# A change to a kernel

A Trainium2 kernel in raw Bass. Each change is traced through the code before it is run; then its result is given, and at the end why.

## The inputs

From the reference program:

~~~python
kernel_name = 'mk_seq_postln_d1_jaxref_r8_70a0e4'
~~~

The reference program's inputs, by name, type and shape:

~~~text
L0_attn_states: float32 [8, 256, 128]
L0_attn_Wq: float32 [128, 1024]
L0_attn_bq: float32 [1024]
L0_attn_Wk: float32 [128, 1024]
L0_attn_bk: float32 [1024]
L0_attn_Wv: float32 [128, 1024]
L0_attn_bv: float32 [1024]
L0_attn_Wo: float32 [1024, 128]
L0_attn_bo: float32 [128]
L0_ffn_centroids: float32 [8, 128]
L0_ffn_ln_g: float32 [8, 128]
L0_ffn_ln_b: float32 [8, 128]
L0_ffn_w1: float32 [8, 512, 128]
L0_ffn_b1: float32 [8, 512]
L0_ffn_w2: float32 [8, 128, 512]
L0_ffn_b2: float32 [8, 128]
~~~

## The kernel

This version passes the check below. Parts that the changes do not touch are left out, as marked.

~~~python
import math
from contextlib import ExitStack
import concourse.bass as bass
from concourse import mybir
from concourse.alu_op_type import AluOpType as ALU
ACT = mybir.ActivationFunctionType
AX = mybir.AxisListType
F32 = mybir.dt.float32
F32R = mybir.dt.float32r
BF16 = mybir.dt.bfloat16
F16 = mybir.dt.float16
I32 = mybir.dt.int32
U32 = mybir.dt.uint32
P = 128
EPS = 1e-5
BLOCK_TILES = 4
BLOCK = BLOCK_TILES * P
PAD_TILES = 8
ROW = P + 4
ALPHA, TOKEN, MEAN, RSTD = P, P + 1, P + 2, P + 3
LOADS = 12
RING = 4
PROB_FACTOR = 16.0
VALUE_FACTOR = 4096.0
def value_units(k):
    if k < 0:
        return (0, 1)
    if k < 5:
# ... lines 29 to 50 stand in the diff
    B, S, D = x.shape
    HD = Wq.shape[1]
    E, F, _ = w1.shape
    N = B * S
    DH = 64
    C = HD // P
    BLOCKS = N // BLOCK
    FK = F // P
    TILES = N // P + E - 1
    DV = DH + 1
    WBC = F + FK + 2
    SLOTS = E * N + PAD_TILES * P
    assert (S, D, DH * 2, C, BLOCK) == (2 * P, P, P, 8, 2 * S)
    slots = nc.dram_tensor("slots", [SLOTS, ROW], F32, kind="Internal").ap()
    x_rows = x.rearrange("b s d -> (b s) d")
    out_rows = out.rearrange("b s d -> (b s) d")
    with ExitStack() as ctx:
        def sb(name, shape, dt=F32):
            return ctx.enter_context(nc.sbuf_tensor(name, shape, dt))
        def sem(name):
            return ctx.enter_context(nc.semaphore(name))
        ps_scores = ctx.enter_context(nc.psum_tensor("ps_scores", [P, 3, 512], F32))
# ... lines 73 to 81 stand in the diff
        region = sb("region", [P, E])
        expert_ids = sb("expert_ids", [P, E])
        thresholds = sb("thresholds", [P, 16])
        upto = sb("upto", [P, E, E])
        tile_ids = sb("tile_ids", [P, TILES])
        fill = sb("fill", [P, ROW])
# ... lines 88 to 91 left out
        x_all = sb("x_all", [P, N // P, D])
        xT_hi = sb("xT_hi", [P, 2, BLOCK], F32R)
        xT_lo = sb("xT_lo", [P, 2, BLOCK], F32R)
# ... lines 95 to 108 left out
        aT = sb("aT", [P, BLOCK])
        bv_row = sb("bv_row", [1, HD])
        y = sb("y", [P, BLOCK_TILES, D])
        stats = sb("stats", [P, BLOCK_TILES, 6])
        mv = sb("mv", [P, BLOCK_TILES, 2])
        var_eps = sb("var_eps", [P, BLOCK_TILES, 1])
        minus_half = sb("minus_half", [P, BLOCK_TILES, 1])
        rstd = sb("rstd", [P, BLOCK_TILES, 1])
        pay = sb("pay", [P, BLOCK_TILES, ROW])
        x1T = sb("x1T", [P, BLOCK])
        cenT = sb("cenT", [P, E])
        aff = sb("aff", [P, BLOCK_TILES, E])
# ... lines 121 to 125 left out
        chosen = sb("chosen", [P, BLOCK_TILES, E], BF16)
        seen = sb("seen", [P, E], BF16)
        block_sum = sb("block_sum", [P, E, 1])
        slot8 = sb("slot8", [P, BLOCK_TILES, E])
        slot8c = sb("slot8c", [P, BLOCK_TILES, E])
        slot_f = sb("slot_f", [P, BLOCK_TILES, 1])
        slot_i = sb("slot_i", [P, BLOCK_TILES], U32)
# ... lines 133 to 174 left out
        x_loaded = [sem(f"x_loaded{n}") for n in range(2)]
# ... lines 176 to 182 left out
        small_turned = sem("small_turned")
        small_ready = sem("small_ready")
# ... lines 185 to 192 left out
        work_filled = [sem(f"work_filled{b}") for b in range(WORK_BANKS)]
        work_drained = [sem(f"work_drained{b}") for b in range(WORK_BANKS)]
# ... lines 195 to 197 left out
        probs_masked = sem("probs_masked")
        p_hi_ready = sem("p_hi_ready")
        probs_ready = sem("probs_ready")
# ... lines 201 to 206 stand in the diff
        var_ready = sem("var_ready")
        rstd_ready = sem("rstd_ready")
# ... lines 209 to 215 stand in the diff
        seen_ready = sem("seen_ready")
        slot_ready = sem("slot_ready")
        scatter_begun = sem("scatter_begun")
        scattered = sem("scattered")
# ... lines 220 to 233 left out
        f_filled = sem("f_filled")
        f_drained = sem("f_drained")
        fin_ready = sem("fin_ready")
# ... lines 237 to 242 stand in the diff
            return at % WORK_BANKS, at // WORK_BANKS + 1
        def wait(eng, s, value):
            if value > 0:
                eng.wait_ge(s, value)
# ... lines 247 to 254 left out
        HALF = HD // 2
        block = ctx.enter_context(nc.Block())
        @block.sync
        def _(sp):
            x_tiles = x_rows.rearrange("(t p) d -> p t d", p=P)
            sp.dma_start(x_all[:, 0:BLOCK_TILES, :], x_tiles[:, 0:BLOCK_TILES, :]).then_inc(x_loaded[0], 16)
            for h in range(2):
                for n, w in enumerate((Wq, Wk, Wv)):
                    at = n * HD + h * HALF
# ... lines 264 to 304 left out
        def _(pool):
            count = [0]
            def link(ins):
                count[0] += 1
                ins.then_inc(pool_step, 1)
                pool.wait_ge(pool_step, count[0])
            pool.memset(small_rows[:], 0.0).then_inc(memset_done, 1)
            link(pool.memset(ident[:], 0.0))
            pool.affine_select(out=ident[:], in_=ident[:], compare_op=ALU.not_equal, fill=1.0, base=0,
                               pattern=[[-1, P]], channel_multiplier=1).then_inc(ident_ready, 1)
            pool.memset(bv_parts[:].bitcast(F32), 0.0).then_inc(bv_cleared, 1)
            link(pool.memset(fill[:], 0.0))
            link(pool.iota(fill[:].bitcast(I32)[:, TOKEN:TOKEN + 1], pattern=[[0, 1]], base=N, channel_multiplier=1))
            pool.nop().then_inc(consts_ready, 1)
# ... lines 319 to 327 stand in the diff
            pool.iota(tile_ids[:], pattern=[[1, TILES]], base=0, channel_multiplier=0, allow_small_or_imprecise_dtypes=True)
            pool.iota(token_f[:], pattern=[[P, BLOCK_TILES]], base=0, channel_multiplier=1, allow_small_or_imprecise_dtypes=True)
            link(pool.memset(upto[:], 1.0))
            link(pool.affine_select(out=upto[:], in_=upto[:], compare_op=ALU.is_ge, fill=0.0, base=0,
                                    pattern=[[1, E], [-1, E]], channel_multiplier=0))
            link(pool.memset(v_hi[:, :, :, DH:DV], VALUE_FACTOR))
            link(pool.memset(log_factor[:], math.log(PROB_FACTOR)))
            link(pool.memset(pay[:], 0.0))
            link(pool.memset(minus_half[:], -0.5))
            link(pool.memset(eps[:], EPS))
            link(pool.memset(ones_rows[:].bitcast(F32), 1.0))
            pool.nop().then_inc(consts_ready, 1)
            def mask(g, par):
# ... lines 341 to 374 stand in the diff
                    ap=xg.bitcast(U32)[:, j % LOADS, TOKEN:TOKEN + 1], axis=0), fin[:, j % RING, :], None,
                    bounds_check=N - 1, oob_is_err=False).then_inc(stored[j % LOADS], 16)
            for q in range(LOADS):
                pool.wait_ge(stored[q], 16 * len(range(q, TILES, LOADS)))
        @block.scalar
        def _(act):
            def tanh_qk(g):
                for kind, dst, base in (("q", qT, BQ), ("k", kT, BK)):
                    b, n = work(kind, g)
                    act.wait_ge(work_filled[b], n)
                    act.activation(dst[:, g % 2, :], ps_work[:, b, :], ACT.Tanh,
                                   bias=small[:, base + g % 8:base + g % 8 + 1]).then_inc(work_drained[b], 1)
            def tanh_v(m):
                b, n = work("v", m)
                act.wait_ge(work_filled[b], n)
                wait(act, v_split, m - 1)
                act.activation(v32[:, m % 2, :], ps_work[:, b, :], ACT.Tanh).then_inc(work_drained[b], 1)
# ... lines 392 to 397 left out
            def high_probs(g):
                for part, cols in enumerate((slice(0, 2 * BLOCK), slice(2 * BLOCK, 3 * BLOCK))):
                    act.wait_ge(probs_masked, 2 * g + part + 1)
                    act.copy(p_hi[:, g % 2, cols], probs[:, g % 2, cols]).then_inc(p_hi_ready, 1)
            def high_ctx(g):
                b, n = work("ctxT", g)
                act.wait_ge(work_filled[b], n)
                act.copy(cT_hi[:, g % 2, :], ps_work[:, b, :]).then_inc(cT_hi_ready, 1)
            def tanh_out(b):
                act.wait_ge(proj_filled, b + 1)
                act.activation(aT[:], ps_proj[:], ACT.Tanh, bias=small[:, BO:BO + 1]).then_inc(proj_drained, 1)
            def copy_x1T(blk):
                b, n = work("x1T", blk)
                act.wait_ge(work_filled[b], n)
                act.copy(x1T[:], ps_work[:, b, :]).then_inc(work_drained[b], 1)
            def exp_gate(blk):
                act.wait_ge(top_ready, blk + 1)
                act.activation(exp_neg[:], top[:, :, 0:1], ACT.Exp, scale=-1.0).then_inc(expneg_ready, 1)
            def high_weights(n, h):
                at = n * HD + h * HALF
                act.wait_ge(wqkv_loaded[n][h], 16)
                act.copy(w_hi[n][:, h * HALF:(h + 1) * HALF], stage[:, at:at + HALF]).then_inc(w_hi_ready[n][h], 1)
# ... lines 420 to 422 left out
            for row, n, src in ((BO, 1, bo.rearrange("(c p) -> c p", p=P)), (B1, E * FK, b1.rearrange("e (k p) -> (e k) p", p=P)),
                                (LG, E, ln_g), (LB, E, ln_b), (CEN, E, cen)):
                act.dma_start(small_rows[row:row + n, :], src).then_inc(small_loaded, 16)
            high_weights(0, 0)
            high_weights(1, 0)
            act.wait_ge(small_turned, 1)
            act.copy(small[:, 0:2 * C], ps_ctx[:, 0, 0:2 * C]).then_inc(small_ready, 1)
            high_weights(2, 0)
            act.wait_ge(small_ready, 1)
            tanh_qk(0)
            act.wait_ge(consts_ready, 2)
            for m in value_units(-1):
                tanh_v(m)
            high_weights(2, 1)
            act.wait_ge(small_turned, 2)
            act.copy(small[:, 2 * C:SMALL], ps_ctx[:, 1, 2 * C:SMALL]).then_inc(small_ready, 1)
# ... lines 439 to 467 stand in the diff
                act.wait_ge(turned, n + 1)
                dst = wbv[:, n, 0:F] if n < E else w2T[:, (n - E) * F:(n - E + 1) * F]
                act.copy(dst, ps_scores[:, n % 3, :]).then_inc(turn_drained, 1)
            for n in range(5):
                drain_turned(n)
            tanh_out(BLOCKS - 1)
# ... lines 474 to 484 left out
            def twice(j):
                act.wait_ge(slots_loaded[j % LOADS], 16 * (j // LOADS + 1))
                act.mul(xx[:, j % RING, :], xg[:, j % LOADS, 0:D], 2.0).then_inc(twice_ready, 1)
# ... lines 488 to 497 left out
        def _(dve):
            links = [0]
            def link(ins):
                links[0] += 1
                ins.then_inc(dve_step, 1)
                dve.wait_ge(dve_step, links[0])
            def low_weights(n, h):
                at = n * HD + h * HALF
                dve.wait_ge(w_hi_ready[n][h], 1)
                dve.tensor_tensor(w_lo[n][:, h * HALF:(h + 1) * HALF], stage[:, at:at + HALF],
                                  w_hi[n][:, h * HALF:(h + 1) * HALF],
                                  ALU.subtract).then_inc((wq_split, wk_split, wv_split)[n], 1)
            def split_bv(h):
                cols = slice(h * HALF, (h + 1) * HALF)
# ... lines 512 to 523 stand in the diff
                link(dve.reciprocal(rden[:], c[:, :, :, DH:DV]))
                dve.tensor_tensor(ctxn[:, g % 2].rearrange("p t h d -> p h t d"), c[:, :, :, 0:DH],
                                  rden[:].broadcast_to([P, 2, BLOCK_TILES, DH]), ALU.mult).then_inc(ctx_normed, 1)
            def low_probs(g, part):
                cols = (slice(0, 2 * BLOCK), slice(2 * BLOCK, 3 * BLOCK))[part]
                dve.wait_ge(p_hi_ready, 2 * g + part + 1)
                dve.tensor_tensor(p_lo[:, g % 2, cols], probs[:, g % 2, cols], p_hi[:, g % 2, cols],
                                  ALU.subtract).then_inc(probs_ready, 1)
            def split_v(m):
                b, n = work("v", m)
                t, heads = m % 4, slice(m % 8 // 4 * C, (m % 8 // 4 + 1) * C)
                dve.wait_ge(work_drained[b], n)
                src, hi = v32[:, m % 2, :].rearrange("p (h d) -> p h d", d=DH), v_hi[:, t, heads, 0:DH]
                link(dve.tensor_scalar(hi, src, VALUE_FACTOR, None, ALU.mult))
                dve.scalar_tensor_tensor(out=v_lo[:, t, heads, :], in0=src, scalar=VALUE_FACTOR, in1=hi,
                                         op0=ALU.mult, op1=ALU.subtract).then_inc(v_split, 1)
            def low_ctx(g):
                b, n = work("ctxT", g)
# ... lines 542 to 563 stand in the diff
                for t in range(BLOCK_TILES):
                    last = dve.tensor_scalar(pay[:, t, 0:D], y[:, t, :], mv[:, t, 0:1], rstd[:, t, :],
                                             ALU.subtract, ALU.mult)
                last.then_inc(x1_ready, 1)
            def inner_stats(blk):
                dve.wait_ge(x1_ready, blk + 1)
                for t in range(BLOCK_TILES):
                    last = dve.bn_stats(stats[:, t, :], pay[:, t, 0:D])
                link(last)
                for t in range(BLOCK_TILES):
                    last = dve.bn_aggr(mv[:, t, :], stats[:, t, :])
# ... lines 575 to 586 stand in the diff
                dve.wait_ge(top_ready, blk + 1)
                for t in range(BLOCK_TILES):
                    last = dve.max_index(top_at[:, t, :], top[:, t, :], aff[:, t, :])
                link(last)
# ... lines 591 to 610 stand in the diff
                dve.tensor_scalar(token_f[:], token_f[:], float(BLOCK), None, ALU.add)
                if blk < BLOCKS - 1:
# ... lines 613 to 619 stand in the diff
            dve.wait_ge(bv_loaded, 16)
            split_bv(0)
            low_weights(2, 0)
            split_bv(1)
            for m in value_units(-1):
                split_v(m)
            low_weights(2, 1)
# ... lines 627 to 672 stand in the diff
            dve.tensor_copy(wbv[:, :, F + FK + 1:F + FK + 2], small[:, LB:LB + E].unsqueeze(2))
# ... lines 674 to 679 stand in the diff
            b, n = work("count", 0)
            dve.wait_ge(work_filled[b], n)
            link(dve.tensor_copy(n_e[:], ps_work[:, b, 0:E]))
            link(dve.tensor_tensor(over[:], n_e[:].unsqueeze(2).broadcast_to([P, E, 16]),
                                   thresholds[:].unsqueeze(1).broadcast_to([P, E, 16]), ALU.is_gt))
            link(dve.tensor_reduce(tiles_e[:].unsqueeze(2), over[:], AX.X, ALU.add))
# ... lines 686 to 697 left out
            dve.sem_inc(table_ready, 1)
# ... lines 699 to 745 left out
        def _(pe):
            def fill_work(kind, n):
                b, n = work(kind, n)
                wait(pe, work_drained[b], n - 1)
                return b
            def drained(kind, n):
                b, n = work(kind, n)
                pe.wait_ge(work_drained[b], n)
            def transposes(b, tiles):
                for t in range(BLOCK_TILES):
                    last = pe.transpose(ps_work[:, b, t * P:(t + 1) * P], tiles[t], ident[:])
                last.then_inc(work_filled[b], 1)
            def product3(o, lhs, rhs, start=True, stop=True):
# ... lines 759 to 773 stand in the diff
                    b = fill_work(kind, g)
                    cols = slice(i * P, (i + 1) * P)
                    product3(ps_work[:, b, :], (w_hi[w][:, cols], w_lo[w][:, cols]),
                             (xT_hi[:, blk % 2, :], xT_lo[:, blk % 2, :])).then_inc(work_filled[b], 1)
            def project_v(m):
                blk, t, half = m // 8, m % 4, m % 8 // 4
                if m in (0, 4):
                    pe.wait_ge(wv_split, 1 + half)
                    pe.wait_ge(bv_split, 1 + half)
# ... lines 783 to 789 stand in the diff
                product3(ps_work[:, b, :], (xT_hi[:, blk % 2, toks], xT_lo[:, blk % 2, toks]),
                         (w_hi[2][:, cols], w_lo[2][:, cols]), start=False).then_inc(work_filled[b], 1)
            def scores(g):
                drained("k", g)
                par = g % 2
                def second_tile(hh, bb):
                    rows, o, at = slice(hh * DH, (hh + 1) * DH), bb * S + P, hh * S + bb * P
# ... lines 797 to 811 left out
            def contexts(g):
                pair, par = g % 8, g % 2
# ... lines 814 to 819 stand in the diff
                        first, second = hh * BLOCK + bb * S, 2 * BLOCK + hh * S + bb * P
                        for qt, kt, at in ((0, 0, first), (1, 0, first + P), (1, 1, second)):
                            cols, tok = slice(at, at + P), 2 * bb + kt
                            o = ps_ctx[:, hh, (2 * bb + qt) * DV:(2 * bb + qt + 1) * DV]
                            pe.matmul(o, p_hi[:, par, cols], v_hi[:, tok, h, :], start=(kt == 0), stop=False)
# ... lines 825 to 830 stand in the diff
                b = fill_work("ctxT", g)
                transposes(b, [ctxn[:, g % 2, t].rearrange("p h d -> p (h d)") for t in range(BLOCK_TILES)])
            def project_out(g):
                blk, c = g // 8, g % 8
                if g == 0:
                    pe.wait_ge(wout_split, 1)
                if c == 0:
                    wait(pe, proj_drained, blk)
                drained("ctxT", g)
                cols = slice(c * P, (c + 1) * P)
                last = product3(ps_proj[:], (w_hi[3][:, cols], w_lo[3][:, cols]),
# ... lines 842 to 847 stand in the diff
                transposes(b, [aT[:, t * P:(t + 1) * P] for t in range(BLOCK_TILES)])
            def turn_x1(blk):
# ... lines 850 to 878 stand in the diff
            pe.wait_ge(small_loaded, 16 * N_SMALL)
            pe.transpose(ps_ctx[:, 1, 0:P], small_rows[:], ident[:]).then_inc(small_turned, 1)
            for m in value_units(-1):
# ... lines 882 to 912 stand in the diff
                    pe.wait_ge(turn_drained, n - 2)
                for k in range(FK):
                    src = w1n[:, n * FK + k, :] if n < E else w2n[:, n - E, k * P:(k + 1) * P]
# ... lines 916 to 926 stand in the diff
            project_out(GROUPS - 1)
            turn_weights(5)
            turn_attn(BLOCKS - 1)
            for n in range(6, 12):
# ... lines 931 to 940 stand in the diff
                last = pe.matmul(ps_work[:, b, 0:E], ones[:], chosen[:, t, :], start=False, stop=(t == BLOCK_TILES - 1))
            last.then_inc(work_filled[b], 1)
            def turn_n(j):
# ... lines 944 to 946 left out
                pe.transpose(ps_work[:, j % 2, 0:P], nrm[:, j % 2, :], ident[:]).then_inc(nT_filled, 1)
            def up(j):
# ... lines 949 to 951 left out
                for k in range(FK):
                    last = pe.matmul(ps_scores[:, j % 2, k * P:(k + 1) * P], wst[:, j % RING, k * P:(k + 1) * P],
                                     hin[:, j % 2, :], start=True, stop=True)
                last.then_inc(h_filled, 1)
            def down(j):
# ... lines 957 to 960 left out
                for k in range(FK):
                    last = pe.matmul(ps_down[j % 2], hT[:, j % 2, k * P:(k + 1) * P],
# ... lines 963 to 978 left out
def kernel(**inputs):
# ... lines 980 to 985 left out
    for name in _INS:
        a = _np.ascontiguousarray(inputs[name])
        arrays[f"in_{name}_dram"] = a
        args.append(nc.dram_tensor(f"in_{name}_dram", a.shape, _mybir.dt.from_np(a.dtype), kind="ExternalInput").ap())
    for i, (shape, dtype) in enumerate(_OUTS):
        dt = _mybir.dt.from_np(_np.dtype(dtype))
        args.append(nc.dram_tensor(f"out_{i}_dram", shape, dt, kind="ExternalOutput").ap())
# ... lines 993 to 996 left out
~~~

## The check

Each version is built for the chip and then run in the instruction-level simulator with its race detector on. The run must end, and the outputs must be finite and agree with the reference within bounds. A version can fail by a data race, a semaphore race, a deadlock, NaN or inf, wrong values, a read of memory that it has not written, or a refusal by the build. The simulator fills memory that was never written with NaN and refuses most reads of bytes that still belong to an earlier tile. The race detector takes semaphore waits and drains, with what follows from them, as order. Queue order serves between TensorE's matmuls and transposes, except in the row-tile case below; on another engine it does not order a compute instruction's write after an earlier compute instruction's read, whatever the distance. It also counts as data races, when nothing orders them, two engines on one PSUM bank and 32-partition quadrant, reads included; two matmuls from different row tiles of one tiling mode into one bank and quadrant; and two Pool instructions in which different Q7 cores both read or both write the same 16 partitions, the cores being counted from each operand's start partition. A wait on an engine's compute instruction covers its earlier compute instructions. Most reads of SBUF or PSUM bytes last written under another tensor's name are refused, padding included.

## Change 1, to the kernel above

~~~diff
--- before.py
+++ after.py
@@ -29,22 +29,27 @@
         return ((2, 3), (4,), (5,), (6,), (7, 8))[k]
     return (k + 4,)
 def bank_plan(groups):
-    blocks = groups // 8
-    plan = [("xT", 0), ("q", 0), ("k", 0)] + [("v", m) for m in value_units(-1)]
+    last = groups // 8 - 1
+    plan = [("q", 0), ("k", 0)] + [("v", m) for m in value_units(-1)]
     for k in range(groups):
-        i, s = k % 8, k // 8
+        if k + 1 < groups:
+            plan += [("q", k + 1), ("k", k + 1)]
         if k >= 2:
             plan.append(("ctxT", k - 2))
-        if k + 1 < groups:
-            plan += [("q", k + 1), ("k", k + 1)]
         plan += [("v", m) for m in value_units(k) if m < groups]
-        if i == 2 and s + 1 < blocks:
-            plan.append(("xT", s + 1))
-        if s >= 1:
-            plan += {3: [("attn", s - 1)], 5: [("x1T", s - 1)], 6: [("aff", s - 1)], 7: [("rank", s - 1)]}.get(i, [])
-    last = blocks - 1
-    return plan + [("ctxT", groups - 2), ("ctxT", groups - 1), ("attn", last), ("x1T", last), ("aff", last),
-                   ("rank", last), ("count", 0)]
+    return plan + [("ctxT", groups - 2), ("aff", last - 1), ("rank", last - 1), ("ctxT", groups - 1), ("attn", last),
+                   ("x1T", last), ("aff", last), ("rank", last), ("count", 0)]
+def slot_plan(blocks):
+    plan = {}
+    for b in range(blocks):
+        for h in range(2):
+            if b >= 1:
+                plan.setdefault(8 * (b - 1) + 1 + h, []).append(("xT", b, h))
+            plan.setdefault(8 * (b + 1) + 3 + h, []).append(("attn", b, h))
+            plan.setdefault(8 * (b + 1) + 6 + h, []).append(("x1T", b, h))
+        plan.setdefault(8 * (b + 2), []).append(("aff", b, None))
+        plan.setdefault(8 * (b + 2) + 1, []).append(("rank", b, None))
+    return {k: v for k, v in plan.items() if k < 8 * blocks}
 WORK_BANKS = 2
 WARM_MATMULS = 14
 def attention_moe(nc, x, Wq, bq, Wk, bk, Wv, bv, Wo, bo, cen, ln_g, ln_b, w1, b1, w2, b2, out):
@@ -73,9 +78,12 @@
         ps_ctx = ctx.enter_context(nc.psum_tensor("ps_ctx", [P, 2, 512], F32))
         ps_work = ctx.enter_context(nc.psum_tensor("ps_work", [P, WORK_BANKS, 512], F32))
         ps_proj = ctx.enter_context(nc.psum_tensor("ps_proj", [P, 512], F32))
+        EX = BLOCK_TILES * DV
+        beside = ps_ctx[:, :, EX:EX + P]
+        beside_aff = ps_ctx[:, 0, EX + P:EX + P + BLOCK_TILES * E]
+        beside_rank = ps_ctx[:, 1, EX + P:EX + P + BLOCK_TILES * E]
         ps_down = [ps_scores[:, 2, 0:D], ps_proj[:, 0:D]]
         ident = sb("ident", [P, P])
-        seen_keys = sb("seen_keys", [P, P])
         before = sb("before", [P, P], BF16)
         ones = sb("ones", [P, P], BF16)
         ones_rows = sb("ones_rows", [P, P], F32R)
@@ -201,6 +209,9 @@
         v_split = sem("v_split")
         ctx_ready = sem("ctx_ready")
         ctx_normed = sem("ctx_normed")
+        beside_drained = sem("beside_drained")
+        xT_split = sem("xT_split")
+        x1T_copied = sem("x1T_copied")
         cT_hi_ready = sem("cT_hi_ready")
         proj_filled = sem("proj_filled")
         proj_drained = sem("proj_drained")
@@ -209,7 +220,6 @@
         mvout_ready = sem("mvout_ready")
         sdout_ready = sem("sdout_ready")
         x1_ready = sem("x1_ready")
-        x1T_ready = sem("x1T_ready")
         top_ready = sem("top_ready")
         expneg_ready = sem("expneg_ready")
         chosen_ready = sem("chosen_ready")
@@ -237,6 +247,8 @@
         stored = [sem(f"stored{n}") for n in range(LOADS)]
         GROUPS = 8 * BLOCKS
         plan = bank_plan(GROUPS)
+        slots_of = slot_plan(BLOCKS)
+        slots_before = [sum(len(v) for at, v in slots_of.items() if at < k) for k in range(GROUPS + 1)]
         place_in_plan = {what: at for at, what in enumerate(plan)}
         def work(kind, n):
             at = place_in_plan[(kind, n)]
@@ -319,9 +331,6 @@
             link(pool.memset(ones[:], 1.0))
             link(pool.affine_select(out=before[:], in_=ones[:], compare_op=ALU.is_gt, fill=0.0, base=0,
                                     pattern=[[1, P]], channel_multiplier=-1))
-            link(pool.memset(seen_keys[:], 1.0))
-            link(pool.affine_select(out=seen_keys[:], in_=seen_keys[:], compare_op=ALU.is_ge, fill=0.0, base=0,
-                                    pattern=[[1, P]], channel_multiplier=-1))
             pool.iota(region[:], pattern=[[N, E]], base=0, channel_multiplier=0, allow_small_or_imprecise_dtypes=True)
             pool.iota(expert_ids[:], pattern=[[1, E]], base=0, channel_multiplier=0, allow_small_or_imprecise_dtypes=True)
             pool.iota(thresholds[:], pattern=[[P, 16]], base=0, channel_multiplier=0, allow_small_or_imprecise_dtypes=True)
@@ -341,34 +350,34 @@
                 for part, (start, end, step) in enumerate(((0, 2 * BLOCK, S), (2 * BLOCK, 3 * BLOCK, P))):
                     pool.wait_ge(exp_done, 2 * g + part + 1)
                     v = probs[:, par, start:end].rearrange("p (n q) -> p n q", q=step)[:, :, 0:P]
-                    pool.tensor_tensor(v, v, seen_keys[:].unsqueeze(1).broadcast_to([P, 4, P]),
-                                       ALU.mult).then_inc(probs_masked, 1)
+                    pool.affine_select(out=v, in_=v, compare_op=ALU.is_ge, fill=0.0, base=0,
+                                       pattern=[[0, 4], [1, P]], channel_multiplier=-1).then_inc(probs_masked, 1)
             def root(b, inner):
                 pool.wait_ge(var_ready, 2 * b + inner + 1)
                 pool.tensor_tensor(pay[:, :, RSTD:RSTD + 1] if inner else rstd[:], var_eps[:], minus_half[:],
                                    ALU.pow).then_inc(rstd_ready, 1)
-            def scatter(b):
-                if b == 0:
+            def scatter(b, t):
+                if b == 0 and t == 0:
                     pool.wait_ge(slots_filled, 64)
                 pool.wait_ge(slot_ready, b + 1)
-                pool.sem_inc(scatter_begun, 1)
-                for t in range(BLOCK_TILES):
-                    pool.indirect_dma_start(slots, bass.IndirectOffsetOnAxis(ap=slot_i[:, t:t + 1], axis=0),
-                                            pay[:, t, :], None, bounds_check=SLOTS - 1,
-                                            oob_is_err=False).then_inc(scattered, 16)
+                pool.indirect_dma_start(slots, bass.IndirectOffsetOnAxis(ap=slot_i[:, t:t + 1], axis=0),
+                                        pay[:, t, :], None, bounds_check=SLOTS - 1,
+                                        oob_is_err=False).then_inc(scattered, 16)
             for k in range(GROUPS):
                 i, s = k % 8, k // 8
-                if i == 2 and s >= 2:
-                    scatter(s - 2)
                 mask(k, k % 2)
                 if s >= 1 and i == 4:
                     root(s - 1, 0)
-                if s >= 1 and i == 6:
+                if s >= 1 and i == 5:
                     root(s - 1, 1)
-            scatter(BLOCKS - 2)
+                if s >= 2 and 1 <= i <= 4:
+                    scatter(s - 2, i - 1)
+            for t in range(BLOCK_TILES):
+                scatter(BLOCKS - 2, t)
             root(BLOCKS - 1, 0)
             root(BLOCKS - 1, 1)
-            scatter(BLOCKS - 1)
+            for t in range(BLOCK_TILES):
+                scatter(BLOCKS - 1, t)
             for j in range(TILES):
                 pool.wait_ge(fin_ready, j + 1)
                 pool.indirect_dma_start(out_rows, bass.IndirectOffsetOnAxis(
@@ -439,29 +448,27 @@
             act.wait_ge(small_ready, 2)
             for k in range(GROUPS):
                 i, s = k % 8, k // 8
-                if k >= 2:
-                    high_ctx(k - 2)
+                if s >= 1 and i == 3:
+                    tanh_out(s - 1)
                 exp_scores(k)
-                if s >= 1 and i == 2:
-                    tanh_out(s - 1)
-                if s >= 1 and i == 6:
-                    copy_x1T(s - 1)
-                if s >= 2 and i == 0:
-                    exp_gate(s - 2)
                 if k + 1 < GROUPS:
                     tanh_qk(k + 1)
                 if k == 1:
                     act.wait_ge(wout_loaded, 16)
                     act.copy(w_hi[3][:], stage[:, 3 * HD:4 * HD]).then_inc(wout_hi_ready, 1)
+                if k >= 2:
+                    high_ctx(k - 2)
                 high_probs(k)
+                if s >= 2 and i == 1:
+                    exp_gate(s - 2)
                 for m in value_units(k):
                     if m < GROUPS:
                         tanh_v(m)
                 if k == 0:
                     high_weights(0, 1)
                     high_weights(1, 1)
+            high_ctx(GROUPS - 2)
             exp_gate(BLOCKS - 2)
-            high_ctx(GROUPS - 2)
             high_ctx(GROUPS - 1)
             wbv = wb[:].rearrange("p (e c) -> p e c", e=E)
             def drain_turned(n):
@@ -512,12 +519,19 @@
                 link(dve.tensor_copy(bv_parts[0:1, cols], bv_row[:, cols]))
                 dve.tensor_tensor(bv_parts[32:33, cols], bv_row[:, cols], bv_parts[0:1, cols],
                                   ALU.subtract).then_inc(bv_split, 1)
-            def split_xT(blk):
-                b, n = work("xT", blk)
-                dve.wait_ge(work_filled[b], n)
-                link(dve.tensor_copy(xT_hi[:, blk % 2, :], ps_work[:, b, :]))
-                dve.tensor_tensor(xT_lo[:, blk % 2, :], ps_work[:, b, :], xT_hi[:, blk % 2, :],
-                                  ALU.subtract).then_inc(work_drained[b], 1)
+            def split_xT(blk, src, cols):
+                link(dve.tensor_copy(xT_hi[:, blk % 2, cols], src))
+                return dve.tensor_tensor(xT_lo[:, blk % 2, cols], src, xT_hi[:, blk % 2, cols], ALU.subtract)
+            def split_first_xT():
+                dve.wait_ge(small_turned, 1)
+                split_xT(0, ps_proj[:], slice(0, BLOCK)).then_inc(xT_split, 2)
+            def split_xT_beside(blk, h):
+                src = beside
+                hi, lo = (w[:, blk % 2, h * 2 * P:(h + 1) * 2 * P].rearrange("p (a c) -> p a c", a=2)
+                          for w in (xT_hi, xT_lo))
+                link(dve.tensor_copy(hi, src))
+                dve.tensor_tensor(lo, src, hi, ALU.subtract).then_inc(beside_drained, 1)
+                dve.sem_inc(xT_split, 1)
             def normalise(g):
                 dve.wait_ge(ctx_ready, g + 1)
                 c = ps_ctx[:, :, 0:BLOCK_TILES * DV].rearrange("p h (t e) -> p h t e", e=DV)
@@ -542,22 +556,31 @@
                 dve.wait_ge(cT_hi_ready, g + 1)
                 dve.tensor_tensor(cT_lo[:, g % 2, :], ps_work[:, b, :], cT_hi[:, g % 2, :],
                                   ALU.subtract).then_inc(work_drained[b], 1)
+            def stats_of(tiles):
+                for t in tiles:
+                    last = dve.bn_stats(stats[:, t, :], y[:, t, :])
+                return last
+            def moments():
+                for t in range(BLOCK_TILES):
+                    last = dve.bn_aggr(mv[:, t, :], stats[:, t, :])
+                link(last)
+                dve.tensor_scalar(var_eps[:], mv[:, :, 1:2], EPS, None, ALU.add).then_inc(var_ready, 1)
+            def residual_beside(blk, h):
+                at = blk * BLOCK_TILES + 2 * h
+                link(dve.tensor_tensor(y[:, 2 * h:2 * h + 2, :], beside, x_all[:, at:at + 2, :], ALU.add))
+                dve.sem_inc(beside_drained, 1)
+                link(stats_of((2 * h, 2 * h + 1)))
+                if h == 1:
+                    moments()
             def residual_1(blk):
                 b, n = work("attn", blk)
                 dve.wait_ge(work_filled[b], n)
-                if blk == 1:
-                    dve.wait_ge(x_loaded[1], 16)
                 dve.tensor_tensor(y[:].rearrange("p t d -> p (t d)"), ps_work[:, b, :],
                                   x_all[:, blk * BLOCK_TILES:(blk + 1) * BLOCK_TILES, :].rearrange("p t d -> p (t d)"),
                                   ALU.add).then_inc(work_drained[b], 1)
                 dve.wait_ge(work_drained[b], n)
-                for t in range(BLOCK_TILES):
-                    last = dve.bn_stats(stats[:, t, :], y[:, t, :])
-                link(last)
-                for t in range(BLOCK_TILES):
-                    last = dve.bn_aggr(mv[:, t, :], stats[:, t, :])
-                link(last)
-                dve.tensor_scalar(var_eps[:], mv[:, :, 1:2], EPS, None, ALU.add).then_inc(var_ready, 1)
+                link(stats_of(range(BLOCK_TILES)))
+                moments()
             def layer_norm_1(blk):
                 dve.wait_ge(rstd_ready, 2 * blk + 1)
                 wait(dve, scattered, 16 * BLOCK_TILES * blk)
@@ -575,12 +598,20 @@
                 link(last)
                 dve.tensor_copy(pay[:, :, MEAN:MEAN + 1], mv[:, :, 0:1])
                 dve.tensor_scalar(var_eps[:], mv[:, :, 1:2], EPS, None, ALU.add).then_inc(var_ready, 1)
-            def choose(blk):
+            def copy_x1T_beside(blk, h):
+                link(dve.tensor_copy(x1T[:, h * 2 * P:(h + 1) * 2 * P].rearrange("p (a c) -> p a c", a=2), beside))
+                dve.sem_inc(beside_drained, 1)
+                dve.sem_inc(x1T_copied, 1)
+            def take_aff_beside(blk):
+                link(dve.tensor_copy(aff[:].rearrange("p t e -> p (t e)"), beside_aff))
+                dve.sem_inc(beside_drained, 1)
+            def take_aff(blk):
                 b, n = work("aff", blk)
                 dve.wait_ge(work_filled[b], n)
                 dve.tensor_copy(aff[:].rearrange("p t e -> p (t e)"),
                                 ps_work[:, b, 0:BLOCK_TILES * E]).then_inc(work_drained[b], 1)
                 dve.wait_ge(work_drained[b], n)
+            def choose(blk):
                 for t in range(BLOCK_TILES):
                     last = dve.max(top[:, t, :], aff[:, t, :])
                 last.then_inc(top_ready, 1)
@@ -591,20 +622,23 @@
                 link(dve.tensor_copy(top_f[:], top_at[:, :, 0:1]))
                 dve.tensor_tensor(chosen[:], expert_ids[:].unsqueeze(1).broadcast_to([P, BLOCK_TILES, E]),
                                   top_f[:].broadcast_to([P, BLOCK_TILES, E]), ALU.is_equal).then_inc(chosen_ready, 1)
+            def add_region(src):
+                link(dve.tensor_tensor(slot8[:], src.rearrange("p (t e) -> p t e", e=E),
+                                       region[:].unsqueeze(1).broadcast_to([P, BLOCK_TILES, E]), ALU.add))
+            def take_ranks_beside(blk):
+                add_region(beside_rank)
+                dve.sem_inc(beside_drained, 1)
             def take_ranks(blk):
                 b, n = work("rank", blk)
                 dve.wait_ge(work_filled[b], n)
-                dve.tensor_tensor(slot8[:], ps_work[:, b, 0:BLOCK_TILES * E].rearrange("p (t e) -> p t e", e=E),
-                                  region[:].unsqueeze(1).broadcast_to([P, BLOCK_TILES, E]),
-                                  ALU.add).then_inc(work_drained[b], 1)
+                add_region(ps_work[:, b, 0:BLOCK_TILES * E])
+                dve.sem_inc(work_drained[b], 1)
             def place(blk):
                 dve.wait_ge(rstd_ready, 2 * blk + 2)
                 dve.wait_ge(expneg_ready, blk + 1)
                 link(dve.tensor_scalar(exp_one[:], exp_neg[:], 1.0, None, ALU.add))
                 dve.reciprocal(pay[:, :, ALPHA:ALPHA + 1], exp_one[:])
                 dve.tensor_copy(pay[:].bitcast(I32)[:, :, TOKEN:TOKEN + 1], token_f[:])
-                b, n = work("rank", blk)
-                dve.wait_ge(work_drained[b], n)
                 link(dve.tensor_tensor(slot8c[:], slot8[:], chosen[:], ALU.mult))
                 link(dve.tensor_reduce(slot_f[:], slot8c[:], AX.X, ALU.add))
                 dve.tensor_copy(slot_i[:].unsqueeze(2), slot_f[:]).then_inc(slot_ready, 1)
@@ -613,7 +647,7 @@
                     link(dve.tensor_reduce(block_sum[:], chosen[:].rearrange("p t e -> p e t"), AX.X, ALU.add))
                     dve.tensor_tensor(seen[:].unsqueeze(2), seen[:].unsqueeze(2), block_sum[:], ALU.add).then_inc(seen_ready, 1)
             dve.wait_ge(small_ready, 1)
-            split_xT(0)
+            split_first_xT()
             low_weights(0, 0)
             low_weights(1, 0)
             dve.wait_ge(bv_cleared, 1)
@@ -627,46 +661,52 @@
             dve.wait_ge(small_ready, 2)
             dve.tensor_copy(cenT[:], small[:, CEN:CEN + E])
             dve.memset(seen[:], 0.0).then_inc(seen_ready, 1)
+            def drain_beside(k):
+                for kind, b, h in slots_of.get(k, ()):
+                    if kind == "xT":
+                        split_xT_beside(b, h)
+                    elif kind == "attn":
+                        residual_beside(b, h)
+                    elif kind == "x1T":
+                        copy_x1T_beside(b, h)
+                    elif kind == "aff":
+                        take_aff_beside(b)
+                    else:
+                        take_ranks_beside(b)
+            dve.wait_ge(x_loaded[1], 16)
             for k in range(GROUPS):
                 i, s = k % 8, k // 8
                 if k >= 1:
-                    low_probs(k - 1, 0)
+                    normalise(k - 1)
+                    drain_beside(k)
                 if k >= 2:
                     low_ctx(k - 2)
-                if k >= 1:
-                    low_probs(k - 1, 1)
-                    for m in value_units(k - 1):
-                        if m < GROUPS:
-                            split_v(m)
-                if k == 1:
+                low_probs(k, 0)
+                low_probs(k, 1)
+                for m in value_units(k):
+                    if m < GROUPS:
+                        split_v(m)
+                if k == 0:
                     low_weights(0, 1)
                     low_weights(1, 1)
-                if k == 2:
+                if k == 1:
                     dve.wait_ge(wout_hi_ready, 1)
                     dve.tensor_tensor(w_lo[3][:], stage[:, 3 * HD:4 * HD], w_hi[3][:], ALU.subtract).then_inc(wout_split, 1)
-                if i == 3 and s + 1 < BLOCKS:
-                    split_xT(s + 1)
                 if s >= 1 and i == 4:
-                    residual_1(s - 1)
+                    layer_norm_1(s - 1)
                 if s >= 1 and i == 5:
-                    layer_norm_1(s - 1)
-                if s >= 1 and i == 6:
                     inner_stats(s - 1)
-                if s >= 1 and i == 7:
-                    choose(s - 1)
                 if s >= 2 and i == 0:
-                    take_ranks(s - 2)
+                    choose(s - 2)
                 if s >= 2 and i == 1:
                     place(s - 2)
-                if k >= 1:
-                    normalise(k - 1)
+            normalise(GROUPS - 1)
+            take_aff(BLOCKS - 2)
+            choose(BLOCKS - 2)
+            low_ctx(GROUPS - 2)
             take_ranks(BLOCKS - 2)
-            low_probs(GROUPS - 1, 0)
-            low_probs(GROUPS - 1, 1)
-            low_ctx(GROUPS - 2)
-            normalise(GROUPS - 1)
+            low_ctx(GROUPS - 1)
             place(BLOCKS - 2)
-            low_ctx(GROUPS - 1)
             wbv = wb[:].rearrange("p (e c) -> p e c", e=E)
             dve.tensor_copy(wbv[:, :, F:F + FK], small[:, B1:B1 + E * FK].rearrange("p (e k) -> p e k", e=E))
             dve.tensor_copy(wbv[:, :, F + FK:F + FK + 1], small[:, LG:LG + E].unsqueeze(2))
@@ -674,6 +714,7 @@
             residual_1(BLOCKS - 1)
             layer_norm_1(BLOCKS - 1)
             inner_stats(BLOCKS - 1)
+            take_aff(BLOCKS - 1)
             choose(BLOCKS - 1)
             take_ranks(BLOCKS - 1)
             place(BLOCKS - 1)
@@ -759,15 +800,14 @@
                 pe.matmul(o, lhs[0], rhs[0], start=start, stop=False)
                 pe.matmul(o, lhs[0], rhs[1], start=False, stop=False)
                 return pe.matmul(o, lhs[1], rhs[0], start=False, stop=stop)
-            def turn_x(blk):
-                if blk < 2:
-                    pe.wait_ge(x_loaded[blk], 16)
-                b = fill_work("xT", blk)
-                transposes(b, [x_all[:, blk * BLOCK_TILES + t, :] for t in range(BLOCK_TILES)])
+            def turn_first_x():
+                pe.wait_ge(x_loaded[0], 16)
+                for t in range(BLOCK_TILES):
+                    pe.transpose(ps_proj[:, t * P:(t + 1) * P], x_all[:, t, :], ident[:])
             def project_qk(g):
                 blk, i = g // 8, g % 8
                 if i == 0:
-                    drained("xT", blk)
+                    pe.wait_ge(xT_split, 2 * (blk + 1))
                 for w, kind in enumerate(("q", "k")):
                     if g in (0, 4):
                         pe.wait_ge((wq_split, wk_split)[w], 1 + g // 4)
@@ -783,7 +823,7 @@
                 if m == 0:
                     pe.wait_ge(consts_ready, 2)
                 if m % 8 == 0:
-                    drained("xT", blk)
+                    pe.wait_ge(xT_split, 2 * (blk + 1))
                 b = fill_work("v", m)
                 toks, cols = slice(t * P, (t + 1) * P), slice(half * 512, (half + 1) * 512)
                 pe.matmul(ps_work[:, b, :], ones_rows[:], bv_parts[:, cols], start=True, stop=False)
@@ -814,6 +854,8 @@
                 if pair % 4 == 0:
                     pe.wait_ge(v_split, g // 4 * 4 + 4)
                 pe.wait_ge(probs_ready, 2 * (g + 1))
+                wait(pe, beside_drained, slots_before[g + 1])
+                wait(pe, ctx_normed, g)
                 for bb in range(2):
                     for hh in range(2):
                         h = 2 * pair + hh
@@ -825,6 +867,8 @@
                             pe.matmul(o[:, 0:DH], p_hi[:, par, cols], v_lo[:, tok, h, :], start=False, stop=False)
                             last = pe.matmul(o, p_lo[:, par, cols], v_hi[:, tok, h, :], start=False,
                                              stop=(kt == qt))
+                for kind, b, h in slots_of.get(g + 1, ()):
+                    last = write_beside(kind, b, h)
                 last.then_inc(ctx_ready, 1)
             def turn_ctx(g):
                 pe.wait_ge(ctx_normed, g + 1)
@@ -842,6 +886,39 @@
                                 (cT_hi[:, g % 2, :], cT_lo[:, g % 2, :]), start=(c == 0), stop=(c == C - 1))
                 if c == C - 1:
                     last.then_inc(proj_filled, 1)
+            def two_beside(tiles):
+                for n, tile in enumerate(tiles):
+                    last = pe.transpose(beside[:, n, :], tile, ident[:])
+                return last
+            def write_beside(kind, blk, h):
+                if kind == "xT":
+                    if blk == 1 and h == 0:
+                        pe.wait_ge(x_loaded[1], 16)
+                    return two_beside([x_all[:, blk * BLOCK_TILES + 2 * h + n, :] for n in range(2)])
+                if kind == "attn":
+                    pe.wait_ge(proj_drained, blk + 1)
+                    return two_beside([aT[:, t * P:(t + 1) * P] for t in (2 * h, 2 * h + 1)])
+                if kind == "x1T":
+                    pe.wait_ge(x1_ready, blk + 1)
+                    return two_beside([pay[:, t, 0:D] for t in (2 * h, 2 * h + 1)])
+                if kind == "aff":
+                    pe.wait_ge(x1T_copied, 2 * (blk + 1))
+                    return affinities(beside_aff)
+                pe.wait_ge(chosen_ready, blk + 1)
+                pe.wait_ge(seen_ready, blk + 1)
+                return ranks(beside_rank)
+            def affinities(o):
+                for t in range(BLOCK_TILES):
+                    last = pe.matmul(o[:, t * E:(t + 1) * E], x1T[:, t * P:(t + 1) * P], cenT[:], start=True, stop=True)
+                return last
+            def ranks(o):
+                pe.matmul(o, before[:], chosen[:].rearrange("p t e -> p (t e)"), start=True, stop=False)
+                pe.matmul(o, ones[:], seen[:].unsqueeze(1).broadcast_to([P, BLOCK_TILES, E]), start=False, stop=False)
+                for t in range(BLOCK_TILES - 1):
+                    later = BLOCK_TILES - 1 - t
+                    last = pe.matmul(o[:, (t + 1) * E:], ones[:], chosen[:, t:t + 1, :].broadcast_to([P, later, E]),
+                                     start=False, stop=(later == 1))
+                return last
             def turn_attn(blk):
                 pe.wait_ge(proj_drained, blk + 1)
                 b = fill_work("attn", blk)
@@ -850,29 +927,22 @@
                 pe.wait_ge(x1_ready, blk + 1)
                 b = fill_work("x1T", blk)
                 transposes(b, [pay[:, t, 0:D] for t in range(BLOCK_TILES)])
-            def affinities(blk):
-                drained("x1T", blk)
+            def last_affinities(blk):
+                if blk == BLOCKS - 1:
+                    drained("x1T", blk)
+                else:
+                    pe.wait_ge(x1T_copied, 2 * (blk + 1))
                 b = fill_work("aff", blk)
-                for t in range(BLOCK_TILES):
-                    last = pe.matmul(ps_work[:, b, t * E:(t + 1) * E], x1T[:, t * P:(t + 1) * P], cenT[:],
-                                     start=True, stop=True)
-                last.then_inc(work_filled[b], 1)
-            def ranks(blk):
+                affinities(ps_work[:, b, 0:BLOCK_TILES * E]).then_inc(work_filled[b], 1)
+            def last_ranks(blk):
                 pe.wait_ge(chosen_ready, blk + 1)
                 pe.wait_ge(seen_ready, blk + 1)
                 b = fill_work("rank", blk)
-                o = ps_work[:, b, 0:BLOCK_TILES * E]
-                pe.matmul(o, before[:], chosen[:].rearrange("p t e -> p (t e)"), start=True, stop=False)
-                pe.matmul(o, ones[:], seen[:].unsqueeze(1).broadcast_to([P, BLOCK_TILES, E]), start=False, stop=False)
-                for t in range(BLOCK_TILES - 1):
-                    later = BLOCK_TILES - 1 - t
-                    last = pe.matmul(o[:, (t + 1) * E:], ones[:], chosen[:, t:t + 1, :].broadcast_to([P, later, E]),
-                                     start=False, stop=(later == 1))
-                last.then_inc(work_filled[b], 1)
+                ranks(ps_work[:, b, 0:BLOCK_TILES * E]).then_inc(work_filled[b], 1)
             pe.wait_ge(ident_ready, 1)
             for n in range(WARM_MATMULS):
                 pe.matmul(ps_scores[:, 0, 0:P], ident[:], ident[:], start=True, stop=True)
-            turn_x(0)
+            turn_first_x()
             pe.wait_ge(qk_bias_loaded, 32)
             pe.transpose(ps_ctx[:, 0, 0:2 * C], small_rows[0:2 * C, :], ident[0:2 * C, 0:2 * C]).then_inc(small_turned, 1)
             project_qk(0)
@@ -882,31 +952,20 @@
                 project_v(m)
             for k in range(GROUPS):
                 i, s = k % 8, k // 8
-                if k >= 2:
-                    turn_ctx(k - 2)
                 scores(k)
                 if k + 1 < GROUPS:
                     project_qk(k + 1)
-                if k == 1:
-                    pe.wait_ge(small_ready, 2)
                 if k >= 1:
+                    if k == 1:
+                        pe.wait_ge(small_ready, 2)
                     contexts(k - 1)
+                if k >= 2:
+                    turn_ctx(k - 2)
                 for m in value_units(k):
                     if m < GROUPS:
                         project_v(m)
-                if k >= 2:
-                    project_out(k - 2)
-                if i == 2 and s + 1 < BLOCKS:
-                    turn_x(s + 1)
-                if s >= 1:
-                    if i == 3:
-                        turn_attn(s - 1)
-                    if i == 5:
-                        turn_x1(s - 1)
-                    if i == 6:
-                        affinities(s - 1)
-                    if i == 7:
-                        ranks(s - 1)
+                if k >= 3:
+                    project_out(k - 3)
             def turn_weights(n):
                 pe.wait_ge(exp_done, 2 * GROUPS)
                 if n >= 3:
@@ -916,11 +975,14 @@
                     last = pe.transpose(ps_scores[:, n % 3, k * P:(k + 1) * P], src, ident[:])
                 last.then_inc(turned, 1)
             turn_ctx(GROUPS - 2)
+            project_out(GROUPS - 3)
             contexts(GROUPS - 1)
-            project_out(GROUPS - 2)
+            last_affinities(BLOCKS - 2)
             pe.wait_ge(wffn_loaded, 48)
             for n in range(0, 3):
                 turn_weights(n)
+            project_out(GROUPS - 2)
+            last_ranks(BLOCKS - 2)
             turn_ctx(GROUPS - 1)
             for n in range(3, 5):
                 turn_weights(n)
@@ -931,10 +993,10 @@
                 turn_weights(n)
             turn_x1(BLOCKS - 1)
             turn_weights(12)
-            affinities(BLOCKS - 1)
+            last_affinities(BLOCKS - 1)
             for n in range(13, 16):
                 turn_weights(n)
-            ranks(BLOCKS - 1)
+            last_ranks(BLOCKS - 1)
             b = fill_work("count", 0)
             pe.matmul(ps_work[:, b, 0:E], ones[:], seen[:], start=True, stop=False)
             for t in range(BLOCK_TILES):
~~~

### Trace

1. Hunks in order.
- `bank_plan`: drops xT entries and in-loop attn/x1T/aff/rank; each k is now q, k, ctxT, v. `slot_plan` is new.
- PSUM: `beside` is ps_ctx columns 260:388 of both banks; `beside_aff` (bank 0) and `beside_rank` (bank 1) start at 388. `seen_keys` is gone.
- Semaphores: `beside_drained`, `xT_split`, `x1T_copied` added; `x1T_ready` removed. `slots_before` is new.
- Pool: mask by `affine_select`; scatter split per t, without `scatter_begun`; inner root at i == 5.
- ACT: high_ctx follows tanh_qk; tanh_out at i == 3; x1T copy leaves the loop.
- DVE: first xT from ps_proj, drains beside ctx, normalise first, low_probs(k) in trip k.
- PE: contexts(g) gains two waits and `write_beside`; project_out lags by 3; the tail is reordered.

2. Bank order. PE start: q0, k0, v0, v1. Trip 0: q1, k1, v2, v3. Trip 4: q5, k5, ctxT2, v7, v8. Last trip: ctxT(G-3). Tail: ctxT(G-2), aff, rank of last-1, ctxT(G-1), attn, x1T, aff, rank, count. All match `bank_plan`.

3. Could two banks deadlock? Usually, in trip k, q(k+1) needs ctxT(k-3) drained (DVE trip k-1). Usually k(k+1) needs v(k-1) (ACT trip k-1), ctxT(k-2) needs q(k+1), and v(k) needs k(k+1). In trip 4, v8 needs ctxT2, drained by low_ctx(2) before DVE's v work. contexts(k-1) needs probs_ready 2k and ctx_normed k-1, both from DVE trip k-1. high_ctx(k-2) needs turn_ctx(k-2), which needs those and its bank drained. low_probs(k) then needs mask(k), which Pool does before roots or scatters. The order is acyclic.

4. ps_ctx collisions. contexts(g) waits `beside_drained` for all slots at <= g and `ctx_normed` g. Slots at g+1 are written in contexts(g), before `ctx_ready`, and read after normalise(g). Thus contexts(1) waits for one drained slot (xT 1,0), and contexts(2) for two. contexts(G-1) uses slots_before[G], which exists. At k = 17, if BLOCKS > 3, rank 0 is followed by xT 3,0: different columns, serial writes. A start clears has_written bits of the bank, not data, as the PSUM page of the Trainium skill says; every ctx group is complete by then, and each rank group completes before the next start. No partial sum is lost.

5. Does `dve.sem_inc(xT_split, 1)` fire too soon? The lo subtract in `split_xT_beside` increments beside_drained but is not linked, and the PSUM page warns that a sequencer increment is no completion signal. So xT_split alone does not cover xT_lo. First readers of block b: project_v(8b) in trip 8b-4 and project_qk(8b) in trip 8b-1. For b = 1, trip 4 first runs contexts(3), which waits slots_before[4] = 2, the completion increments of both subtracts. For general b, contexts(8(b-1)+3) includes slots +1 and +2. The wait on `beside_drained` closes it. Other drains link before sem_inc.

6. First xT: turn_first_x fills ps_proj, and the small transpose behind it on PE raises small_turned, which DVE waits for. The final subtract increments xT_split by 2 on completion. project_qk(0) waits for 2, hence project_out(0) cannot overwrite ps_proj early. The Trainium skill gives compute semaphores steps of 1, yet the language accepts a count argument; a step of 2 is a small build risk.

7. Reuse of probability and context buffers. exp_scores(k) now precedes high_ctx(k-2); may it overwrite probs still read by low_probs(k-2)? PE issued contexts(k-2), which waits probs_ready 2(k-1), before scores(k), whose result the exp must consume. Its exact wait is in left-out lines, but scores must be filled first. high_probs(k) follows high_ctx(k-2), so contexts(k-2) has finished with p_hi. low_probs(k) follows normalise(k-1), protecting p_lo. cT_hi: high_ctx(k-2) replaces k-4, whose project_out ended PE trip k-1 before turn_ctx(k-2). In the tail project_out(G-3) precedes turn_ctx(G-1). ctxn and rden are covered by contexts(k-1) waiting ctx_normed k-1.

8. Values. split_v(8) replaces the half read by contexts 0..3; DVE trip 4 begins with normalise(3). split_v(12) in trip 8 follows normalise(7). contexts(0) wants v_split 4, met by trip 0; contexts(4) wants 8, met by trip 4; contexts(8) in trip 9 wants 12, met by m = 11 in trip 7.

9. Layer norm chain for block b = s-1. project_out(8s-1) is in trip 8s+2; tanh_out begins ACT trip 8s+3; attn halves drain at 8s+3 and 8s+4. project_out(8s) in trip 8s+3 waits proj_drained s. The half-1 drain calls moments, Pool root 0 runs in i 4 after mask, then layer_norm_1. Its wait on scattered 64(s-1) needs scatter(s-2, 3), issued after that root in the same Pool trip; slot_ready dates from trip 8s+1. No cycle. x1T halves at 8s+6 and 8s+7 have x1_ready. aff at 8s+8 waits both linked x1T copies.

10. Ranks: choose(b) ends trip 8(b+2), the rank matmuls run inside contexts(8(b+2)), and place(b) follows take_ranks. seen_ready b+1 is one memset plus places 0..b-1. place's removed rank wait is replaced by the link in `add_region`. slot_i and pay of the previous block are free because layer_norm_1(b) waited on its scatters.

11. Operands. DVE reads of `beside` are [P,2,128] with one PSUM input, and tile n lands at column h*256 + n*128, matching hi, lo and x1T slices. If E is 8, columns end at 420. The mask keeps q - p >= 0 over a [P,4,P] view, the same triangle as seen_keys. x_loaded[1] is awaited by both DVE and PE; block 0 of x_all reaches DVE through small_turned.

12. Tail. ACT: high_ctx(G-2), exp_gate, high_ctx(G-1). DVE: normalise, take_aff, choose, low_ctx(G-2), take_ranks, low_ctx(G-1), place. PE: ctxT(G-2), contexts, aff, project_out(G-2), rank, turn_ctx(G-1). aff needs ctxT(G-3) drained, rank needs ctxT(G-2), ctxT(G-1) needs aff: each is reached. x1T_copied 2(B-1) is reached in trip G-1.

13. Removed increment: does anything wait on `scatter_begun`? Its declaration stays and no printed line waits on it. The SP body and the late DVE code are left out, so a waiter there cannot be excluded; it would hang. Similarly SP's issue of x_loaded[1] is unseen.

14. Weighing: no printed line leaves an access unordered. The riskiest new access is the PE read of xT_lo behind an unlinked sem_inc, closed by `wait(pe, beside_drained, slots_before[g + 1])`. The remaining doubt is an unseen waiter on scatter_begun. The forecast is a pass.

Verdict before the run: it passes the check (chance of passing: 77 in 100).

### Result

The version passed the check. It also gave the right result on a Trainium2 chip.

## Why change 1 passed

A near version deadlocked:

~~~text
DeadlockException: Deadlock detected!
simulate(): machine quiescent with 38 timeline(s) still parked — deadlock:
  core 0 I-1419: parked on SemWait { wait: SyncWait { sync_type: semaphore, id: 191, ant_name: Some("h_filled"), wait_mode: sem_ge_imm, wait_value: Some(1), wait_reg: None }, receive_overhead_ns: 8 }
  core 0 I-2420: parked on SemWait { wait: SyncWait { sync_type: semaphore, id: 135, ant_name: Some("work_filled1"), wait_mode: sem_ge_imm, wait_value: Some(67), wait_reg: None }, receive_overhead_ns: 7 }
[cut]
~~~

From that version to this one:

~~~diff
--- before.py
+++ after.py
@@ -419,5 +419,5 @@
                 b, n = work("x1T", blk)
                 act.wait_ge(work_filled[b], n)
-                act.copy(x1T[:], ps_work[:, b, :]).then_inc(x1T_copied, 2)
+                act.copy(x1T[:], ps_work[:, b, :]).then_inc(work_drained[b], 1)
             def exp_gate(blk):
                 act.wait_ge(top_ready, blk + 1)
@@ -929,5 +929,8 @@
                 transposes(b, [pay[:, t, 0:D] for t in range(BLOCK_TILES)])
             def last_affinities(blk):
-                pe.wait_ge(x1T_copied, 2 * (blk + 1))
+                if blk == BLOCKS - 1:
+                    drained("x1T", blk)
+                else:
+                    pe.wait_ge(x1T_copied, 2 * (blk + 1))
                 b = fill_work("aff", blk)
                 affinities(ps_work[:, b, 0:BLOCK_TILES * E]).then_inc(work_filled[b], 1)
~~~

The easiest place to break is the last block's x1T. It keeps its turn in `bank_plan`, while earlier blocks go through `beside` and count on `x1T_copied`. Each turn in a work bank that a later fill of that bank follows must end with one increment of that bank's `work_drained`, because `wait(pe, work_drained[b], n - 1)` guards the next fill. That rule comes from the code.

In this version `copy_x1T` ends with `.then_inc(work_drained[b], 1)`, and `last_affinities` takes `drained("x1T", blk)` for the last block.

The near version raised `x1T_copied` by 2 instead. Its affinities could go on, but the bank was one drain short. The plan has 4 × GROUPS + 7 entries. With BLOCKS = 4 (inferred, not printed) that is 135: x1T at 131 is bank 1 turn 66, aff at 132 is bank 0, rank at 133 is bank 1 turn 67. `last_ranks` then waits for 66 drains of bank 1, which holds 65. TensorE never fills the rank turn, so `take_ranks` stays parked on `work_filled1` at 67, the value in the message. The wait on `h_filled` at 1 is likely a later stage behind the stopped TensorE queue. The printed part of the message, which is cut, does not show TensorE's own wait.

The trace in hindsight. The forecast was right. Step 2, which matched the whole bank order, and step 12, which checked the tail, decided it. Step 12 stopped at ctxT(G-1), however. The drains behind the last attn, x1T, aff, rank and count, where the near version hung, were never followed.

Step 3 is false in its indices: "k(k+1) needs v(k-1)" should usually name v(k+3), filled in trip k-1, and "v(k) needs k(k+1)" should name v(k+4). The trips and the conclusion stand.

Step 7 gives one reason for two buffers. The wait of `contexts(k-1)` on `ctx_normed` k-1 covers `rden`. It does not cover `ctxn`: `normalise(k-1)` reuses the half that `turn_ctx(k-3)` read, and is safe because it waits for `ctx_ready` k, raised by `contexts(k-1)`, which TensorE issues after `turn_ctx(k-3)`.

Step 7 left the exact wait of `exp_scores` to omitted lines. Step 13 did the same for `scatter_begun` and the load of `x_loaded[1]`. The finished run settles that neither starves a waiter. It also settles step 6's doubt: the increment by 2 is accepted.

To carry over. When most uses of a rotating PSUM bank move to another path and the last block stays, check that each remaining planned turn that a later fill follows still raises that bank's drain semaphore, and follow the count to the next fill of the same bank. A consumer released by another semaphore does not replace that increment.
